# A change to a kernel

A Trainium2 kernel in raw Bass. Each change is traced through the code before it is run; then its result is given, and at the end why.

## The inputs

From the reference program:

~~~python
kernel_name = 'mk_macaron_d1_jaxref_r8_9536fc'
_drawn_inputs = setup_inputs
def setup_inputs(seed: int=0):
    np.random.seed(seed)
    _w = jnp.asarray
    def _L0_attn_setup():
        import jax, jax.numpy as jnp
        import numpy as np
        B, T, D, S = (8, 512, 256, 128)
        def _layernorm(x, gamma, beta, eps=1e-05):
            mu = jnp.mean(x, axis=-1, keepdims=True)
            var = jnp.var(x, axis=-1, keepdims=True)
            return (x - mu) * jax.lax.rsqrt(var + eps) * gamma + beta
        key = jax.random.key(seed)
        ks = jax.random.split(key, 9)
        sd = 0.02
        return {'x': jax.random.normal(ks[0], (B, T, D), dtype=jnp.float32), 'gamma': jnp.ones((D,), dtype=jnp.float32), 'beta': jnp.zeros((D,), dtype=jnp.float32), 'W_in': jax.random.normal(ks[1], (D, 3 * S), dtype=jnp.float32) * sd, 'b_in': jnp.zeros((3 * S,), dtype=jnp.float32), 'W_out': jax.random.normal(ks[2], (S, D), dtype=jnp.float32) * sd, 'b_out': jnp.zeros((D,), dtype=jnp.float32), 'W_skip': jax.random.normal(ks[3], (D, D), dtype=jnp.float32) * sd, 'b_skip': jnp.zeros((D,), dtype=jnp.float32)}
    _L0_attn_in = _L0_attn_setup()
    def _L0_ffn_setup():
        import jax, jax.numpy as jnp
        import numpy as np
        import math
        N_EMBD = 256
        N_HEAD = 16
        HEAD_DIM = N_EMBD // N_HEAD
        B, T = (2, 256)
        key = jax.random.key(seed)
        k1, k2, k3 = jax.random.split(key, 3)
        x = jax.random.normal(k1, (B, T, N_EMBD), dtype=jnp.float32)
        W_gate = jax.random.normal(k2, (N_HEAD, N_EMBD), dtype=jnp.float32) * 0.02
        W_qkv = jax.random.normal(k3, (3 * N_EMBD, N_EMBD), dtype=jnp.float32) * 0.02
        return {'x': x, 'W_gate': W_gate, 'W_qkv': W_qkv}
    _L0_ffn_in = _L0_ffn_setup()
    _d = {'L0_attn_x': _L0_attn_in['x'], 'L0_attn_gamma': _L0_attn_in['gamma'], 'L0_attn_beta': _L0_attn_in['beta'], 'L0_attn_W_in': _L0_attn_in['W_in'], 'L0_attn_b_in': _L0_attn_in['b_in'], 'L0_attn_W_out': _L0_attn_in['W_out'], 'L0_attn_b_out': _L0_attn_in['b_out'], 'L0_attn_W_skip': _L0_attn_in['W_skip'], 'L0_attn_b_skip': _L0_attn_in['b_skip'], 'L0_ffn_W_gate': _L0_ffn_in['W_gate'], 'L0_ffn_W_qkv': _L0_ffn_in['W_qkv']}
    _x0 = _d['L0_attn_x']
    _d['L0_attn_x'] = jax.random.normal(jax.random.fold_in(jax.random.key(seed), 1), (1, 2048, 256), dtype=_x0.dtype)
    del _x0
    return _d
def setup_inputs(seed=0):
    import zlib
    import numpy as np
    out = dict(_drawn_inputs(seed))
    spreads = {'L0_attn_gamma': (1.0, 0.6),
     'L0_attn_beta': (0.0, 0.8),
     'L0_attn_b_in': (0.0, 0.8),
     'L0_attn_b_out': (0.0, 0.1),
     'L0_attn_b_skip': (0.0, 0.1)}
    factors = {'L0_attn_W_in': 3.771,
     'L0_attn_W_out': 3.696,
     'L0_ffn_W_gate': 4.967,
     'L0_ffn_W_qkv': 4.142}
    for name, (base, spread) in spreads.items():
        noise = np.random.default_rng([zlib.crc32(name.encode()), seed]).standard_normal(out[name].shape)
        drawn = base * np.exp(spread * noise) if base else spread * noise
        out[name] = jnp.asarray(drawn.astype(out[name].dtype))
    for name, factor in factors.items():
        out[name] = (out[name] * factor).astype(out[name].dtype)
    return out
~~~

## The kernel

This version passes the check below. Parts that the changes do not touch are left out, as marked.

~~~python
import concourse.bass as bass
from concourse import mybir
from contextlib import ExitStack
T = 2048
D = 256
H = 16
HD = D // H
S = 128
P = 128
EPS = 1e-5
NT = T // P
QW = 512
NCH = T // QW
TC = QW // P
GH = 4
NG = H // GH
NU = NCH * NG
UW = GH * QW
DC = D // P
VW = 32
LAG = 2
RING = 3
TAIL = 3
SCALE = 1.0 / HD ** 0.5
NEG = -1e30
Q_PART = (0, 0, 1, 1, 2, 0)
K_PART = (0, 1, 0, 1, 0, 2)
KQ = HD * len(Q_PART)
KM = KQ + 2
def key_tiles(c):
    return TC * (c + 1)
def slots(c):
    return 2 * key_tiles(c)
def max_banks(c):
    return GH * TC * c + 1 + 2 * GH + GH // 2
def before(of, c):
    return NG * sum(of(i) for i in range(c))
KT_ALL, SLOT_ALL, MB_ALL = (before(f, NCH) for f in (key_tiles, slots, max_banks))
def max_pieces(c):
    banks = []
    for hh in range(GH):
        for i in range(TC):
            for cc in range(c):
                banks.append([(hh, i, cc * QW, QW, 0, cc)])
    k0 = c * QW
    banks.append([(hh, 0, k0, P, P * hh, c) for hh in range(GH)])
    for hh in range(GH):
        banks.append([(hh, 2, k0, 3 * P, 0, c)])
        banks.append([(hh, 3, k0, 4 * P, 0, c)])
        if hh % 2:
            banks.append([(h, 1, k0, 2 * P, 2 * P * (h % 2), c) for h in (hh - 1, hh)])
    assert len(banks) == max_banks(c)
    return banks
def spread(steps, fills, tail):
    out, total, done, put = [], sum(s[2] for s in steps), 0, 0
    n = max(0, fills - tail)
    for s in steps:
        out.append(s)
        done += s[2]
        while put < n and put < n * done / total:
            out.append(("max", put, 0))
            put += 1
    while put < fills:
        out.append(("max", put, 0))
        put += 1
    return out
def unit_steps(c, mc, with_row):
    steps = []
    n = key_tiles(c)
    for j in range(n):
        w = QW - P * (j if j < TC else 0)
        steps.append(("qk", (j, 0), 2 * w))
        steps.append(("qk", (j, 1), 2 * w))
        if j:
            steps.append(("pv", j - 1, 4 * w))
        if j == 1 and with_row:
            steps.append(("row", None, 0))
    steps.append(("pv", n - 1, 4 * P))
    return spread(steps, 0 if mc is None else max_banks(mc), TAIL)
def ring(steps):
    return [a if kind == "max" else kind for kind, a, _ in steps if kind in ("max", "row")]
def key_tile(c, j):
    return (TC * c + j, j) if j < TC else (j - TC, 0)
def ahead(l, c, hf):
    if hf == 0:
        return l, c, LAG
    if c < NCH - 1:
        return l, c + 1, 0
    return (l + 1, 0, 0) if l == 0 else None
def pair_steps(l, c, hf, last):
    nxt = ahead(l, c, hf)
    return unit_steps(c, nxt and nxt[1], not last)
def pairs():
    return [(2 * NCH * l + 2 * c + hf, l, c, hf) for l in range(2) for c in range(NCH) for hf in range(2)]
def side_work():
    side = {b: [] for b in range(4 * NCH)}
    side[0] = [("norm", 0, 0), ("turn", 0, 0), ("norm", 0, 1), ("heads", 0, 0), ("turn", 0, 1),
               ("keys", 0, 0), ("heads", 0, 1), ("norm", 0, 2), ("keys", 0, 1)]
    side[1] += [("turn", 0, 2), ("heads", 0, 2), ("norm", 0, 3)]
    side[2] += [("keys", 0, 2)]
    side[3] += [("turn", 0, 3), ("heads", 0, 3)]
    side[3] += [("norms", 0, 0)]
    side[4] += [("keys", 0, 3)]
    for c in range(NCH):
        at = side[2 * c + 4]
        at += [("turns", 0, c)]
        if c:
            at += [("turn", 1, c - 1)]
        at += [("gates", 0, c)]
        if c < NCH - 1:
            at += [("norms", 0, c + 1)]
        if c:
            at += [("heads", 1, c - 1)]
        at += [("branch", 0, c), ("norm", 1, c)]
        if c:
            side[2 * c + 5] += [("keys", 1, c - 1)]
    last = NCH - 1
    side[2 * last + 6] += [("turn", 1, last), ("heads", 1, last)]
    side[2 * last + 7] += [("keys", 1, last)]
    return side
SIDE = side_work()
ORDER = [s for b in sorted(SIDE) for s in SIDE[b]]
def norm_number(l, c):
    n = 0
    for kind, ll, cc in ORDER:
        if kind == "norm":
            if (ll, cc) == (l, c):
                return n
            n += 1
        elif kind == "norms":
            n += 2
    raise ValueError(l, c)
def branch_number(c):
    n = 0
    for kind, _, cc in ORDER:
        if kind == "norms":
            if cc == c:
                return n
            n += 2
        n += kind == "norm"
    raise ValueError(c)
def macaron_block(nc, x, gamma, beta, w_in, b_in, w_out, b_out, w_skip, b_skip, w_gate, w_qkv, out):
    f32, bf16 = mybir.dt.float32, mybir.dt.bfloat16
    ALU, ACT, AX = mybir.AluOpType, mybir.ActivationFunctionType, mybir.AxisListType.X
    q_scratch = nc.dram_tensor("q_scratch", (2 * NCH, 3, DC, P, QW), bf16, kind="Internal").ap()
    ctx = ExitStack()
    with ctx:
        def sb(name, shape, dt=f32):
            return ctx.enter_context(nc.sbuf_tensor(name, shape, dt))
        def pb(name, shape, dt=f32):
            return ctx.enter_context(nc.psum_tensor(name, shape, dt))
        def sem(name):
            return ctx.enter_context(nc.semaphore(name))
        x_sb = sb("x_sb", [P, NT, D])
# ... lines 155 to 167 left out
        ident = sb("ident", [P, P])
# ... lines 169 to 204 left out
        o_sb = sb("o_sb", [P, QW])
        rec = sb("rec", [P, GH * TC])
        y_att = sb("y_att", [P, GH * TC, HD])
# ... lines 208 to 218 left out
        ps_o = pb("ps_o", [P, QW])
        ps_m = ps_x[2]
        ps_ob = ps_o[:, 0:QW // 2].bitcast(bf16)
        def as_rows(bank):
            return bank[0:2 * GH * TC, 0:P // 2].bitcast(bf16)
# ... lines 224 to 267 left out
        s_oe = sem("s_oe")
        s_ot = sem("s_ot")
        s_rc = sem("s_rc")
        s_ya = sem("s_ya")
        s_xa = sem("s_xa")
# ... lines 273 to 286 left out
        def bands(c):
            return x_sb[:, TC * c:TC * c + TC, :]
        @block.sync
        def _(sp):
            for c in range(NCH):
                sp.dma_start(bands(c), x[0, c * QW:(c + 1) * QW, :].rearrange("(t p) d -> p t d", p=P))\
                    .then_inc(s_xld[c], 16)
            sp.dma_start(w_in_sb[:, :, :], w_in.rearrange("(a p) e -> p a e", p=P)).then_inc(s_wld[1], 16)
            sp.dma_start(w_skip_sb[:, :, :], w_skip.rearrange("(a p) e -> p a e", p=P)).then_inc(s_wld[1], 16)
            sp.dma_start(w_out_sb[:, :], w_out).then_inc(s_wld[1], 16)
            sp.dma_start(gamma_c[:, :], gamma.rearrange("(a p) -> p a", p=P),
                         allow_slow_non_contiguous=True).then_inc(s_wld[2], 16)
            sp.dma_start(beta_c[:, :], beta.rearrange("(a p) -> p a", p=P),
                         allow_slow_non_contiguous=True).then_inc(s_wld[2], 16)
            sp.dma_start(b_in_c[:, :], b_in.rearrange("(a p) -> p a", p=P),
                         allow_slow_non_contiguous=True).then_inc(s_wld[2], 16)
            sp.dma_start(b_out_r[:, :], b_out.partition_broadcast(P)).then_inc(s_wld[3], 16)
            sp.dma_start(b_skip_r[:, :], b_skip.partition_broadcast(P)).then_inc(s_wld[3], 16)
            def heads(l, c):
                n = NCH * l + c
                sp.wait_ge(s_q3, 2 * n + 2)
                sp.dma_start(q_scratch[n].rearrange("a b p t -> p a b t"), q_part[:, :, :, :])\
                    .then_inc(s_qw, 16)
                sp.wait_ge(s_qw, 16 * (n + 1))
                for r, part in enumerate(Q_PART):
                    for b in range(DC):
                        w = UW * NG // DC
                        o = c * UW * NG + b * w
                        sp.dma_start(
                            q_t[HD * r:HD * r + HD, o:o + w].rearrange("p (h t) -> p h t", t=QW),
                            q_scratch[n, part, b].rearrange("(h d) t -> d h t", d=HD),
                        ).then_inc(s_qt[r], 16)
            def rows_of_maxima(l, v):
                sp.wait_ge(s_mr, v + (NU * l + 1))
                sp.dma_start(q_t[KQ:KM, bass.ds(v * UW, UW)], m_row[:, :]).then_inc(s_md, 16)
            for b, l, c, hf in pairs():
                for kind, ll, cc in SIDE[b]:
                    if kind == "heads":
                        heads(ll, cc)
                if b == 0:
                    rows_of_maxima(0, 0)
                v = NG * c + 2 * hf + 1
                rows_of_maxima(l, v)
                if v + 1 < NU:
                    rows_of_maxima(l, v + 1)
                elif l == 0:
                    rows_of_maxima(1, 0)
                if l == 1 and hf == 1:
                    sp.wait_ge(s_xa, 1 + NU + NG * (c + 1))
                    sp.dma_start(out[0, c * QW:(c + 1) * QW, :].rearrange("(t p) d -> p t d", p=P),
                                 bands(c)).then_inc(s_out, 16)
            sp.wait_ge(s_out, 16 * NCH)
        @block.gpsimd
        def _(pool):
            g = nc.gpsimd
            n_own = [0]
            def own(ins):
                n_own[0] += 1
                ins.then_inc(s_pch, 1)
                pool.wait_ge(s_pch, n_own[0])
            pool.sem_inc(s_xa, 1)
            pool.sem_inc(s_md, 16)
# ... lines 349 to 360 left out
            own(g.memset(v_l[:, :, :, :], 0.0))
            g.memset(v_l[:, :, :, HD:HD + 1], 2.0).then_inc(s_const, 1)
            pool.wait_ge(s_wld[2], 48)
            own(g.tensor_scalar(b_half[:, :], b_in_c[:, 0:1], 0.5, None, ALU.mult))
            pool.wait_ge(s_wld[3], 32)
            g.tensor_tensor(b_sum[:, :], b_out_r[:, :], b_skip_r[:, :], op=ALU.add).then_inc(s_bsum, 1)
            pool.wait_ge(s_const, 1)
            pool.wait_ge(s_bsum, 1)
            def rstd_of(k):
                pool.wait_ge(s_var, k + 1)
                own(g.tensor_scalar(var[:, :], mv[:, :, 1], EPS, None, ALU.add))
                g.tensor_tensor(rstd[:, :], var[:, :], half[:, :], op=ALU.pow).then_inc(s_std, 1)
            def heads(l, c):
                n = NCH * l + c
                for b in range(DC):
                    pool.wait_ge(s_q2, 2 * n + b + 1)
                    g.tensor_tensor(q_part[:, 2, b, :], q_rest[:, b, :], q_part[:, 1, b, :],
                                    op=ALU.subtract).then_inc(s_q3, 1)
                pool.wait_ge(s_k1, n + 1)
                g.tensor_tensor(k_rest[:, :, :], kv[:, :, 0:HD], k_rows[:, :, 0:HD], op=ALU.subtract)\
                    .then_inc(s_kr, 1)
                pool.wait_ge(s_kr, n + 1)
                pool.wait_ge(s_k2, n + 1)
                g.tensor_tensor(k_rows[:, :, KQ - HD:KQ], k_rest[:, :, :], k_rows[:, :, HD:2 * HD],
                                op=ALU.subtract).then_inc(s_krow, 1)
            def unit(l, c, hf, it):
                un = NU * l + NG * c + 2 * hf + it
                for j in range(TC):
                    for hp in range(2):
                        pool.wait_ge(s_exp, it * slots(c) + (SLOT_ALL * l + before(slots, c) + 2 * hf * slots(c)
                                                             + 2 * j + hp + 3))
                        g.tensor_tensor(pace[:, 2 * j + hp:2 * j + hp + 1], half[:, 0:1], half[:, 0:1], op=ALU.add)
                        pr = probs[:, j % 2, 2 * hp:2 * hp + 2, P * j:P * j + P]
                        g.affine_select(out=pr, in_=pr, compare_op=ALU.is_ge, fill=0.0, base=0,
                                        pattern=[[0, 2], [1, P]], channel_multiplier=-1).then_inc(s_msk, 1)
                pool.wait_ge(s_ya, un + 2)
                xs = x_sb[:, TC * c:TC * c + TC, bass.ds(it * GH * HD + 2 * hf * GH * HD, GH * HD)]
                g.tensor_tensor(xs, xs, y_att[:, :, :].rearrange("p (i h) d -> p i (h d)", h=GH),
                                op=ALU.add).then_inc(s_xa, 1)
            def norm(l, c):
                rstd_of(norm_number(l, c))
            def norms(l, c):
                k = branch_number(c)
                rstd_of(k)
                rstd_of(k + 1)
            def turns(l, c):
                pool.wait_ge(s_ln, branch_number(c) + 1)
                g.tensor_tensor(bands(c), bands(c), b_sum[:, :].unsqueeze(1).to_broadcast([P, TC, D]),
                                op=ALU.add).then_inc(s_xb, 1)
            def gates(l, c):
                pool.wait_ge(s_al, c + 1)
                if c:
                    pool.wait_ge(s_h, c)
                g.tensor_scalar(keep[:, :], th[:, :], -0.5, 0.5, ALU.mult, ALU.add)
                g.tensor_scalar(alpha[:, :], th[:, :], 0.5, 0.5, ALU.mult, ALU.add).then_inc(s_kp, 1)
                pool.wait_ge(s_h, c + 1)
                pool.wait_ge(s_tc, c + 1)
                if c:
                    pool.wait_ge(s_rp, 2 * c)
                g.tensor_tensor(y_rec[:, :], hst[:, c % 2, :], tc_sb[:, :], op=ALU.mult).then_inc(s_yr, 1)
            work = {"norm": norm, "norms": norms, "turns": turns, "heads": heads, "gates": gates}
            for b, l, c, hf in pairs():
                for kind, ll, cc in SIDE[b]:
                    if kind in work:
                        work[kind](ll, cc)
                with pool.Fori(0, 2) as it:
                    unit(l, c, hf, it)
        @block.scalar
        def _(act):
            a = nc.scalar
            act.sem_inc(s_exp, 2)
            act.sem_inc(s_oe, 1)
            act.dma_start(wqkv_n[:, :, :], w_qkv.rearrange("(r p) d -> p r d", p=P)).then_inc(s_wld[0], 16)
            act.dma_start(wg_n[:, :], w_gate).then_inc(s_wld[0], 16)
            for r in range(6):
                act.wait_ge(s_wt, r + 1)
# ... lines 437 to 441 left out
            def turn(l, c):
                k = norm_number(l, c)
                n = NCH * l + c
                act.wait_ge(s_tp, k + 1)
                if n:
                    act.wait_ge(s_qp, 2 * n)
                a.activation(ut[:, 0, :], ps_s[0][:, 0, :], ACT.Copy).then_inc(s_ta, 1)
            def heads(l, c):
                n = NCH * l + c
                act.wait_ge(s_gd, n + 1)
                a.activation(ge[:, :, :], gd[:, :, :], ACT.Exp).then_inc(s_ge, 1)
# ... lines 453 to 469 left out
            def keys(l, c):
                act.wait_ge(s_ktp, NCH * l + c + 1)
                a.activation(k_tl[:, l, c * QW:(c + 1) * QW], ps_ob, ACT.Copy).then_inc(s_kt, 1)
            def row(l, v, bank):
                act.wait_ge(s_mt, v + (NU * l + 2))
                act.wait_ge(s_md, 16 * v + (16 * NU * l + 16))
                a.activation(m_row[:, :], as_rows(bank), ACT.Copy).then_inc(s_mr, 1)
            def unit(l, c, hf, it, with_row):
                s0 = SLOT_ALL * l + before(slots, c) + 2 * hf * slots(c)
                k0 = KT_ALL * l + before(key_tiles, c) + 2 * hf * key_tiles(c)
                uses = ring(pair_steps(l, c, hf, not with_row))
                for j in range(key_tiles(c)):
                    i = key_tile(c, j)[1]
                    for hp in range(2):
                        act.wait_ge(s_qk, it * slots(c) + (s0 + 2 * j + hp + 1))
                        if hp == 0:
                            act.wait_ge(s_pv, it * key_tiles(c) + (k0 + j + 1))
                        a.activation(probs[:, j % 2, 2 * hp:2 * hp + 2, P * i:QW],
                                     ps_s[hp][:, :, P * i:QW], ACT.Exp, scale=SCALE).then_inc(s_exp, 1)
                    if j == 2 and with_row:
                        row(l, it + (NG * c + 2 * hf + 1), ps_x[uses.index("row") % RING])
                act.wait_ge(s_pv, it * key_tiles(c) + (k0 + key_tiles(c) + 2))
                a.activation(o_sb[:, :], ps_o[:, :], ACT.Copy).then_inc(s_oe, 1)
            def turns(l, c):
                k = branch_number(c)
                act.wait_ge(s_tp, k + 1)
                if c:
                    act.wait_ge(s_rp, 2 * c)
                a.activation(g_xt[:, 0, :], ps_s[0][:, 0, :], ACT.Copy).then_inc(s_ta, 1)
                act.wait_ge(s_tp, k + 2)
                if c == 0:
                    act.wait_ge(s_wld[2], 48)
                else:
                    act.wait_ge(s_gp, 3 * c)
                a.activation(u2t[:, 0, :], ps_s[1][:, 0, :], ACT.Identity, scale=gamma_c[:, 0:1],
                             bias=beta_c[:, 0:1]).then_inc(s_ta, 1)
            def gates(l, c):
                act.wait_ge(s_gp, 3 * c + 1)
                if c:
                    act.wait_ge(s_kp, c)
                else:
                    act.wait_ge(s_bsum, 1)
                a.activation(th[:, :], ps_x[0][:, :], ACT.Tanh, bias=b_half[:, 0:1], scale=0.5)\
                    .then_inc(s_al, 1)
                act.wait_ge(s_gp, 3 * c + 3)
                if c:
                    act.wait_ge(s_yr, c)
                a.activation(tc_sb[:, :], ps_m[:, :], ACT.Tanh, bias=b_in_c[:, 2:3]).then_inc(s_tc, 1)
# ... lines 518 to 531 left out
        def _(dve):
# ... lines 533 to 536 left out
            def own(ins):
                n_own[0] += 1
                ins.then_inc(s_dch, 1)
                dve.wait_ge(s_dch, n_own[0])
# ... lines 541 to 553 left out
            def norm(l, c):
                n = NCH * l + c
                if l == 0:
                    dve.wait_ge(s_xld[c], 16)
                else:
                    dve.wait_ge(s_x2, 2 * c + 2)
                if n:
                    dve.wait_ge(s_tp, norm_number(*divmod(n - 1, NCH)) + 1)
                layer_norm(norm_number(l, c), bands(c), u)
            def turn(l, c):
                n = NCH * l + c
                dve.wait_ge(s_tp, norm_number(l, c) + 1)
                if n:
                    dve.wait_ge(s_qp, 2 * n)
                v_.tensor_copy(ut[:, 1, :], ps_s[0][:, 1, :]).then_inc(s_tb, 1)
            def heads(l, c):
# ... lines 570 to 588 left out
                for t in range(TC):
                    m = TC * n + t
                    dve.wait_ge(s_kvp, m + 1)
                    w = pick[:, t, :, :].rearrange("p a h -> p (a h)")
                    v_.tensor_tensor(prod[:, :].rearrange("p (g d) -> p g d", d=HD),
                                     ps_x[t % 2][:, :].rearrange("p (g d) -> p g d", d=HD),
                                     w.unsqueeze(2).to_broadcast([P, 2 * H, HD]), op=ALU.mult)\
                        .then_inc(s_kvr, 1)
                    dve.wait_ge(s_kvr, m + 1)
                    last = v_.tensor_reduce(kv[:, t, :].rearrange("p (a d) -> p a d", a=2),
                                            prod[:, :].rearrange("p (a h d) -> p a d h", a=2, h=H),
                                            axis=AX, op=ALU.add)
                    if t < TC - 1:
                        own(last)
                    else:
                        last.then_inc(s_kv, 1)
                        dve.wait_ge(s_kv, n + 1)
                    if t % 2 == 0:
                        b = t // 2
                        dve.wait_ge(s_q1, 2 * n + b + 1)
                        if n:
                            dve.wait_ge(s_q3, 2 * n)
                        v_.tensor_tensor(q_rest[:, b, :], ps_s[1][:, b, :], q_part[:, 0, b, :],
                                         op=ALU.subtract).then_inc(s_qr, 1)
            mxp_h = mxp[:, :, :].rearrange("p (h i) c -> p h i c", h=GH)
            def maxima(l, mc, mg0, it, uses):
                b0 = MB_ALL * l + before(max_banks, mc) + mg0 * max_banks(mc)
                for r, n in enumerate(uses):
                    if n == "row":
                        continue
                    dve.wait_ge(s_xmm, it * max_banks(mc) + (b0 + n + 1))
                    hh, i, _, w, _, piece = max_pieces(mc)[n][0]
                    heads = len(max_pieces(mc)[n])
                    v_.tensor_reduce(mxp_h[:, hh:hh + heads, i, piece],
                                     ps_x[r % RING][:, 0:heads * w].rearrange("p (h k) -> p h k", k=w),
                                     axis=AX, op=ALU.max).then_inc(s_xrd, 1)
            def join(l, mc, mg0, it):
                nv = NU * l + NG * mc + mg0
                b0 = MB_ALL * l + before(max_banks, mc) + mg0 * max_banks(mc)
                dve.wait_ge(s_xrd, it * max_banks(mc) + (b0 + max_banks(mc) + 2))
                v_.tensor_reduce(mxf[:, :], mxp[:, :, 0:mc + 1], axis=AX, op=ALU.max).then_inc(s_c1, 1)
                dve.wait_ge(s_c1, it + (nv + 1))
                dve.wait_ge(s_mt, it + (nv + 1))
                v_.tensor_copy(mx2[:, 0:GH * TC], mxf[:, :]).then_inc(s_c2, 1)
                dve.wait_ge(s_c2, it + (nv + 1))
                v_.tensor_tensor(mx2[:, GH * TC:], mxf[:, :], mx2[:, 0:GH * TC], op=ALU.subtract)\
                    .then_inc(s_mx, 1)
                dve.wait_ge(s_mx, it + (nv + 1))
            def unit(l, c, hf, it, last):
                un = NU * l + NG * c + 2 * hf
                nxt = ahead(l, c, hf)
                if nxt:
                    maxima(*nxt, it, ring(pair_steps(l, c, hf, last)))
                    join(*nxt, it)
                dve.wait_ge(s_ot, it + (un + 1))
                o = ps_o[:, :].rearrange("p (g e) -> p g e", e=VW)
                v_.reciprocal(rec[:, :], o[:, :, HD]).then_inc(s_rc, 1)
                dve.wait_ge(s_rc, it + (un + 1))
                dve.wait_ge(s_xa, it + (un + 1))
                v_.tensor_tensor(y_att[:, :, :], o[:, :, 0:HD],
                                 rec[:, :].unsqueeze(2).to_broadcast([P, GH * TC, HD]), op=ALU.mult)\
                    .then_inc(s_ya, 1)
                dve.wait_ge(s_ya, it + (un + 2))
            def norms(l, c):
                k = branch_number(c)
                dve.wait_ge(s_xa, 1 + NG * (c + 1))
                if c:
                    dve.wait_ge(s_tp, branch_number(c - 1) + 2)
                layer_norm(k, bands(c), u1)
                layer_norm(k + 1, u1, u2)
            def turns(l, c):
                k = branch_number(c)
                dve.wait_ge(s_tp, k + 1)
                if c:
                    dve.wait_ge(s_rp, 2 * c)
                v_.tensor_copy(g_xt[:, 1, :], ps_s[0][:, 1, :]).then_inc(s_tb, 1)
                dve.wait_ge(s_tp, k + 2)
                if c == 0:
                    dve.wait_ge(s_wld[2], 48)
                else:
                    dve.wait_ge(s_gp, 3 * c)
                v_.tensor_scalar(u2t[:, 1, :], ps_s[1][:, 1, :], gamma_c[:, 1:2], beta_c[:, 1:2],
                                 ALU.mult, ALU.add).then_inc(s_tb, 1)
            def gates(l, c):
                dve.wait_ge(s_kp, c + 1)
                dve.wait_ge(s_gp, 3 * c + 2)
                v_.scalar_tensor_tensor(inp[:, :], ps_x[1][:, :], b_in_c[:, 1:2], alpha[:, :],
                                        ALU.add, ALU.mult).then_inc(s_in, 1)
                dve.wait_ge(s_in, c + 1)
                h0 = hst[:, (c - 1) % 2, QW - 1:QW] if c else 0.0
                if c:
                    dve.wait_ge(s_yr, c)
                v_.tensor_tensor_scan(hst[:, c % 2, :], keep[:, :], inp[:, :], h0, ALU.mult, ALU.add)\
                    .then_inc(s_h, 1)
                dve.wait_ge(s_h, c + 1)
            def branch(l, c):
                dve.wait_ge(s_xb, c + 1)
                for i in range(2):
                    dve.wait_ge(s_rp, 2 * c + i + 1)
                    xs = x_sb[:, TC * c + 2 * i:TC * c + 2 * i + 2, :].rearrange("p t d -> p (t d)")
                    v_.tensor_tensor(xs, ps_s[0][:, i, :], xs, op=ALU.add).then_inc(s_x2, 1)
            work = {"norm": norm, "turn": turn, "heads": heads, "norms": norms, "turns": turns,
                    "gates": gates, "branch": branch}
            for b, l, c, hf in pairs():
                for kind, ll, cc in SIDE[b]:
                    if kind in work:
                        work[kind](ll, cc)
                if b == 0:
                    for g0 in range(LAG):
                        maxima(0, 0, g0, 0, range(max_banks(0)))
                        join(0, 0, g0, 0)
                if ahead(l, c, hf):
                    with dve.Fori(0, 2) as it:
                        unit(l, c, hf, it, False)
                else:
                    unit(l, c, hf, 0, False)
                    unit(l, c, hf, 1, True)
        @block.tensor
        def _(pe):
            mm, tr = nc.tensor.matmul, nc.tensor.transpose
            pe.sem_inc(s_pv, 2)
            pe.sem_inc(s_mt, 1)
            pe.wait_ge(s_const, 1)
            pe.wait_ge(s_wld[0], 32)
            for r in range(6):
                if r >= 2:
                    pe.wait_ge(s_wte, r - 1)
                for dc in range(DC):
                    last = tr(ps_s[r % 2][:, dc, 0:P], wqkv_n[:, r, dc * P:(dc + 1) * P], ident[:, :])
                last.then_inc(s_wt, 1)
            for dc in range(DC):
                last = tr(ps_x[0][:, dc * H:(dc + 1) * H], wg_n[:, dc * P:(dc + 1) * P], ident[0:H, 0:H])
            last.then_inc(s_wt, 1)
            pe.wait_ge(s_wte, 7)
            def transpose_rows(k, src, dst):
                pe.wait_ge(s_ln, k + 1)
                if k:
                    pe.wait_ge(s_ta, k)
                    pe.wait_ge(s_tb, k)
                for dc in range(DC):
                    for t in range(TC):
                        last = tr(dst[:, dc, t * P:(t + 1) * P], src[:, t, dc * P:(dc + 1) * P], ident[:, :])
                last.then_inc(s_tp, 1)
            def turn(l, c):
                transpose_rows(norm_number(l, c), u, ps_s[0])
# ... lines 734 to 761 left out
            def keys(l, c):
                n = NCH * l + c
                pe.wait_ge(s_krow, n + 1)
                if n:
                    pe.wait_ge(s_kt, n)
                for t in range(TC):
                    last = tr(ps_ob[:, t * P:(t + 1) * P], k_rows[:, t, :], ident_b[:, :])
                last.then_inc(s_ktp, 1)
            def max_bank(l, mc, mg0, it, n, bank):
                k_t = k_tl[:, l, :]
                for hh, i, key, w, col, piece in max_pieces(mc)[n]:
                    diag = piece == mc
                    q0 = it * UW + ((NG * mc + mg0) * UW + hh * QW + i * P)
                    last = mm(bank[:, col:col + w], q_t[0:KQ, bass.ds(q0, P)], k_t[0:KQ, key:key + w],
                              start=True, stop=not diag)
                    if diag:
                        last = mm(bank[:, col + w - P:col + w], ident_b[:, :], mask_qk[:, :],
                                  start=False, stop=True)
                last.then_inc(s_xmm, 1)
            def unit(l, c, hf, it, with_row):
                u_loc = NG * c + 2 * hf
                un = NU * l + u_loc
                s0 = SLOT_ALL * l + before(slots, c) + 2 * hf * slots(c)
                nxt = ahead(l, c, hf)
                if nxt:
                    ml, mc, mg0 = nxt
                    per = max_banks(mc)
                    b0 = MB_ALL * ml + before(max_banks, mc) + mg0 * per
                else:
                    per, b0 = 0, MB_ALL * 2
                steps = pair_steps(l, c, hf, not with_row)
                k_t, v_sb = k_tl[:, l, :], v_l[:, l, :, :]
                uses = ring(steps)
                pe.wait_ge(s_md, it * 16 + 16 * (un + 2))
                r = 0
                for kind, arg, _ in steps:
                    if kind == "qk":
                        j, hp = arg
                        kt, i = key_tile(c, j)
                        pe.wait_ge(s_exp, it * slots(c) + (s0 + 2 * j + hp + 1))
                        for hh in range(2):
                            q0 = it * UW + (u_loc * UW + (2 * hp + hh) * QW + P * i)
                            last = mm(ps_s[hp][:, hh, P * i:QW], k_t[0:KM, kt * P:(kt + 1) * P],
                                      q_t[0:KM, bass.ds(q0, QW - P * i)], start=True, stop=True)
                        last.then_inc(s_qk, 1)
                    elif kind == "pv":
                        j = arg
                        kt, i = key_tile(c, j)
                        if j < TC:
                            pe.wait_ge(s_msk, it * 2 * TC + (2 * TC * un + 2 * j + 2))
                        else:
                            pe.wait_ge(s_exp, it * slots(c) + (s0 + 2 * j + 4))
                        if j == 0:
                            pe.wait_ge(s_ya, it + (un + 1))
                        for hh in range(GH):
                            last = mm(ps_o[VW * hh:VW * hh + VW, P * i:QW], v_sb[:, kt, :],
                                      probs[:, j % 2, hh, P * i:QW], start=j == 0, stop=j == key_tiles(c) - 1)
                        last.then_inc(s_pv, 1)
                    else:
                        if r < RING:
                            pe.wait_ge(s_xrd, it * per + (b0 + 2))
                        elif uses[r - RING] == "row":
                            pe.wait_ge(s_mr, it + (un + 2))
                        else:
                            pe.wait_ge(s_xrd, it * per + (b0 + uses[r - RING] + 3))
                        if kind == "row":
                            pe.wait_ge(s_mx, it + (un + 2))
                            tr(as_rows(ps_x[r % RING]), mx2[:, :], ident_b[:, :]).then_inc(s_mt, 1)
                        else:
                            max_bank(ml, mc, mg0, it, arg, ps_x[r % RING])
                        r += 1
                pe.wait_ge(s_oe, it + (un + 2))
                if with_row:
                    pe.wait_ge(s_mr, it + (un + 2))
                for i in range(TC):
                    last = tr(ps_o[:, i * P:(i + 1) * P], o_sb[:, i * P:(i + 1) * P], ident[:, :])
                last.then_inc(s_ot, 1)
            def turns(l, c):
                k = branch_number(c)
                transpose_rows(k, u1, ps_s[0])
                transpose_rows(k + 1, u2, ps_s[1])
            def gates(l, c):
                k = branch_number(c)
                pe.wait_ge(s_ta, k + 2)
                pe.wait_ge(s_tb, k + 2)
                if c == 0:
                    pe.wait_ge(s_wld[1], 48)
                for b, bank in enumerate((ps_x[0], ps_x[1], ps_m)):
                    for dc in range(DC):
                        last = mm(bank[:, :], w_in_sb[:, dc, b * S:(b + 1) * S], u2t[:, dc, :],
                                  start=dc == 0, stop=dc == DC - 1)
                    last.then_inc(s_gp, 1)
            def gates_read(c):
                pe.wait_ge(s_al, c + 1)
                pe.wait_ge(s_in, c + 1)
                pe.wait_ge(s_tc, c + 1)
            def branch(l, c):
                pe.wait_ge(s_yr, c + 1)
                for t in range(TC):
                    o = ps_s[0][:, t // 2, (t % 2) * D:(t % 2 + 1) * D]
                    mm(o, y_rec[:, t * P:(t + 1) * P], w_out_sb[:, :], start=True, stop=False)
                    mm(o, g_xt[:, 0, t * P:(t + 1) * P], w_skip_sb[:, 0, :], start=False, stop=False)
                    last = mm(o, g_xt[:, 1, t * P:(t + 1) * P], w_skip_sb[:, 1, :], start=False, stop=True)
                    if t % 2:
                        last.then_inc(s_rp, 1)
            def leave(kind, l, c):
                n = NCH * l + c
                if kind in ("turn", "turns"):
                    k = norm_number(l, c) if kind == "turn" else branch_number(c) + 1
                    pe.wait_ge(s_ta, k + 1)
                    pe.wait_ge(s_tb, k + 1)
                elif kind == "heads":
                    pe.wait_ge(s_gd, n + 1)
                    pe.wait_ge(s_kvr, TC * (n + 1))
                    pe.wait_ge(s_qr, 2 * (n + 1))
                elif kind == "keys":
                    pe.wait_ge(s_kt, n + 1)
                elif kind == "gates":
                    gates_read(c)
                elif kind == "branch":
                    pe.wait_ge(s_x2, 2 * c + 2)
            work = {"turn": turn, "heads": heads, "keys": keys, "turns": turns, "gates": gates,
                    "branch": branch}
            for b, l, c, hf in pairs():
                if any(kind in work for kind, _, _ in SIDE[b]) and b:
                    un = NU * l + NG * c + 2 * hf
                    s0 = SLOT_ALL * l + before(slots, c) + 2 * hf * slots(c)
                    pe.wait_ge(s_exp, s0 + 2)
                    if any(kind == "keys" for kind, _, _ in SIDE[b]):
                        pe.wait_ge(s_ya, un + 1)
                    nxt = ahead(l, c, hf)
                    if nxt:
                        ml, mc, mg0 = nxt
                        pe.wait_ge(s_xrd, MB_ALL * ml + before(max_banks, mc) + mg0 * max_banks(mc) + 2)
                done = []
                for kind, ll, cc in SIDE[b]:
                    if kind in work:
                        if kind == "heads":
                            for k2, _, c2 in done:
                                if k2 == "gates":
                                    gates_read(c2)
                        work[kind](ll, cc)
                        done.append((kind, ll, cc))
                for kind, ll, cc in done:
                    leave(kind, ll, cc)
                nxt = ahead(l, c, hf)
                if b == 0:
                    for r in range(len(Q_PART)):
                        pe.wait_ge(s_qt[r], 16 * DC)
                    for g0 in range(LAG):
                        for n in range(max_banks(0)):
                            pe.wait_ge(s_xrd, g0 * max_banks(0) + 2 + max(0, n + 1 - RING))
                            max_bank(0, 0, g0, 0, n, ps_x[n % RING])
                    pe.wait_ge(s_mx, 1)
                    pe.wait_ge(s_xrd, LAG * max_banks(0) + 2)
                    tr(as_rows(ps_x[max_banks(0) % RING]), mx2[:, :], ident_b[:, :]).then_inc(s_mt, 1)
                    pe.wait_ge(s_mr, 1)
                if nxt and nxt[2] == 0:
                    n = NCH * nxt[0] + nxt[1]
                    pe.wait_ge(s_kt, n + 1)
                    for r in range(len(Q_PART)):
                        pe.wait_ge(s_qt[r], 16 * DC * (n + 1))
                if nxt:
                    with pe.Fori(0, 2) as it:
                        unit(l, c, hf, it, True)
                else:
                    unit(l, c, hf, 0, True)
                    unit(l, c, hf, 1, False)
_INS = ['L0_attn_x', 'L0_attn_gamma', 'L0_attn_beta', 'L0_attn_W_in', 'L0_attn_b_in', 'L0_attn_W_out',
        'L0_attn_b_out', 'L0_attn_W_skip', 'L0_attn_b_skip', 'L0_ffn_W_gate', 'L0_ffn_W_qkv']
_OUTS = [((1, T, D), 'float32')]
def kernel(**inputs):
    import numpy as _np
    import concourse.bacc as _bacc
    from concourse import mybir as _mybir
    from concourse.bass_utils import run_bass_kernel_spmd as _run
    nc = _bacc.Bacc("TRN2", target_bir_lowering=False, num_devices=1)
    arrays, args = {}, []
    for name in _INS:
        a = _np.ascontiguousarray(inputs[name])
        arrays[f"in_{name}_dram"] = a
        args.append(nc.dram_tensor(f"in_{name}_dram", a.shape, _mybir.dt.from_np(a.dtype), kind="ExternalInput").ap())
    for i, (shape, dtype) in enumerate(_OUTS):
        dt = _mybir.dt.from_np(_np.dtype(dtype))
        args.append(nc.dram_tensor(f"out_{i}_dram", shape, dt, kind="ExternalOutput").ap())
    macaron_block(nc, *args)
    r = _run(nc, [arrays], core_ids=[0])
    got = tuple(r.results[0][f"out_{i}_dram"] for i in range(len(_OUTS)))
    return got[0]
~~~

## The check

Each version is built for the chip and then run in the instruction-level simulator with its race detector on. The run must end, and the outputs must be finite and agree with the reference within bounds. A version can fail by a data race, a semaphore race, a deadlock, NaN or inf, wrong values, a read of memory that it has not written, or a refusal by the build. The simulator fills memory that was never written with NaN and refuses most reads of bytes that still belong to an earlier tile.

## Change 1, to the kernel above

~~~diff
--- before.py
+++ after.py
@@ -71,6 +71,8 @@
         w = QW - P * (j if j < TC else 0)
         steps.append(("qk", (j, 0), 2 * w))
         steps.append(("qk", (j, 1), 2 * w))
+        if j == 0:
+            steps.append(("finish", None, 0))
         if j:
             steps.append(("pv", j - 1, 4 * w))
         if j == 1 and with_row:
@@ -79,6 +81,14 @@
     return spread(steps, 0 if mc is None else max_banks(mc), TAIL)
 def ring(steps):
     return [a if kind == "max" else kind for kind, a, _ in steps if kind in ("max", "row")]
+def banks_by_finish(steps):
+    early, late, r, passed = [], [], 0, False
+    for kind, a, _ in steps:
+        if kind == "max":
+            (late if passed else early).append((r, a))
+        passed = passed or kind == "finish"
+        r += kind in ("max", "row")
+    return early, late
 def key_tile(c, j):
     return (TC * c + j, j) if j < TC else (j - TC, 0)
 def ahead(l, c, hf):
@@ -107,11 +117,11 @@
         if c:
             at += [("turn", 1, c - 1)]
         at += [("gates", 0, c)]
-        if c < NCH - 1:
-            at += [("norms", 0, c + 1)]
         if c:
             at += [("heads", 1, c - 1)]
         at += [("branch", 0, c), ("norm", 1, c)]
+        if c < NCH - 1:
+            side[2 * c + 5] += [("norms", 0, c + 1)]
         if c:
             side[2 * c + 5] += [("keys", 1, c - 1)]
     last = NCH - 1
@@ -383,7 +393,13 @@
                 pool.wait_ge(s_k2, n + 1)
                 g.tensor_tensor(k_rows[:, :, KQ - HD:KQ], k_rest[:, :, :], k_rows[:, :, HD:2 * HD],
                                 op=ALU.subtract).then_inc(s_krow, 1)
-            def unit(l, c, hf, it):
+            def add_outputs(l, c, hf, it):
+                pool.wait_ge(s_ya, it + (NU * l + NG * c + 2 * hf + 1))
+                t0, dt, g0, dg = (TC * c, 0, 1, 1) if hf else (TC * ((c - 1) % NCH), TC * (1 if c else 1 - NCH), NG - 1, 1 - NG)
+                xs = x_sb[:, bass.ds(it * dt + t0, TC), bass.ds(it * (dg * GH * HD) + g0 * GH * HD, GH * HD)]
+                g.tensor_tensor(xs, xs, y_att[:, :, :].rearrange("p (i h) d -> p i (h d)", h=GH),
+                                op=ALU.add).then_inc(s_xa, 1)
+            def unit(l, c, hf, it, first):
                 un = NU * l + NG * c + 2 * hf + it
                 for j in range(TC):
                     for hp in range(2):
@@ -393,10 +409,8 @@
                         pr = probs[:, j % 2, 2 * hp:2 * hp + 2, P * j:P * j + P]
                         g.affine_select(out=pr, in_=pr, compare_op=ALU.is_ge, fill=0.0, base=0,
                                         pattern=[[0, 2], [1, P]], channel_multiplier=-1).then_inc(s_msk, 1)
-                pool.wait_ge(s_ya, un + 2)
-                xs = x_sb[:, TC * c:TC * c + TC, bass.ds(it * GH * HD + 2 * hf * GH * HD, GH * HD)]
-                g.tensor_tensor(xs, xs, y_att[:, :, :].rearrange("p (i h) d -> p i (h d)", h=GH),
-                                op=ALU.add).then_inc(s_xa, 1)
+                    if j == 0 and not first:
+                        add_outputs(l, c, hf, it)
             def norm(l, c):
                 rstd_of(norm_number(l, c))
             def norms(l, c):
@@ -423,8 +437,13 @@
                 for kind, ll, cc in SIDE[b]:
                     if kind in work:
                         work[kind](ll, cc)
-                with pool.Fori(0, 2) as it:
-                    unit(l, c, hf, it)
+                if b == 0:
+                    unit(l, c, hf, 0, True)
+                    unit(l, c, hf, 1, False)
+                else:
+                    with pool.Fori(0, 2) as it:
+                        unit(l, c, hf, it, False)
+            add_outputs(2, 0, 0, 0)
         @block.scalar
         def _(act):
             a = nc.scalar
@@ -613,9 +632,7 @@
             mxp_h = mxp[:, :, :].rearrange("p (h i) c -> p h i c", h=GH)
             def maxima(l, mc, mg0, it, uses):
                 b0 = MB_ALL * l + before(max_banks, mc) + mg0 * max_banks(mc)
-                for r, n in enumerate(uses):
-                    if n == "row":
-                        continue
+                for r, n in uses:
                     dve.wait_ge(s_xmm, it * max_banks(mc) + (b0 + n + 1))
                     hh, i, _, w, _, piece = max_pieces(mc)[n][0]
                     heads = len(max_pieces(mc)[n])
@@ -634,21 +651,27 @@
                 v_.tensor_tensor(mx2[:, GH * TC:], mxf[:, :], mx2[:, 0:GH * TC], op=ALU.subtract)\
                     .then_inc(s_mx, 1)
                 dve.wait_ge(s_mx, it + (nv + 1))
-            def unit(l, c, hf, it, last):
-                un = NU * l + NG * c + 2 * hf
-                nxt = ahead(l, c, hf)
-                if nxt:
-                    maxima(*nxt, it, ring(pair_steps(l, c, hf, last)))
-                    join(*nxt, it)
-                dve.wait_ge(s_ot, it + (un + 1))
+            def finish(un, it):
+                dve.wait_ge(s_ot, it + un)
                 o = ps_o[:, :].rearrange("p (g e) -> p g e", e=VW)
                 v_.reciprocal(rec[:, :], o[:, :, HD]).then_inc(s_rc, 1)
-                dve.wait_ge(s_rc, it + (un + 1))
-                dve.wait_ge(s_xa, it + (un + 1))
+                dve.wait_ge(s_rc, it + un)
+                dve.wait_ge(s_xa, it + un)
                 v_.tensor_tensor(y_att[:, :, :], o[:, :, 0:HD],
                                  rec[:, :].unsqueeze(2).to_broadcast([P, GH * TC, HD]), op=ALU.mult)\
                     .then_inc(s_ya, 1)
-                dve.wait_ge(s_ya, it + (un + 2))
+                dve.wait_ge(s_ya, it + (un + 1))
+            def unit(l, c, hf, it, first, last):
+                un = NU * l + NG * c + 2 * hf
+                nxt = ahead(l, c, hf)
+                early, late = banks_by_finish(pair_steps(l, c, hf, last))
+                if nxt:
+                    maxima(*nxt, it, early)
+                if not first:
+                    finish(un, it)
+                if nxt:
+                    maxima(*nxt, it, late)
+                    join(*nxt, it)
             def norms(l, c):
                 k = branch_number(c)
                 dve.wait_ge(s_xa, 1 + NG * (c + 1))
@@ -695,14 +718,15 @@
                         work[kind](ll, cc)
                 if b == 0:
                     for g0 in range(LAG):
-                        maxima(0, 0, g0, 0, range(max_banks(0)))
+                        maxima(0, 0, g0, 0, list(enumerate(range(max_banks(0)))))
                         join(0, 0, g0, 0)
-                if ahead(l, c, hf):
+                if b == 0 or not ahead(l, c, hf):
+                    unit(l, c, hf, 0, b == 0, False)
+                    unit(l, c, hf, 1, False, b > 0)
+                else:
                     with dve.Fori(0, 2) as it:
-                        unit(l, c, hf, it, False)
-                else:
-                    unit(l, c, hf, 0, False)
-                    unit(l, c, hf, 1, True)
+                        unit(l, c, hf, it, False, False)
+            finish(2 * NU, 0)
         @block.tensor
         def _(pe):
             mm, tr = nc.tensor.matmul, nc.tensor.transpose
@@ -778,7 +802,12 @@
                         last = mm(bank[:, col + w - P:col + w], ident_b[:, :], mask_qk[:, :],
                                   start=False, stop=True)
                 last.then_inc(s_xmm, 1)
-            def unit(l, c, hf, it, with_row):
+            def finish(un, it):
+                pe.wait_ge(s_oe, it + (un + 1))
+                for i in range(TC):
+                    last = tr(ps_o[:, i * P:(i + 1) * P], o_sb[:, i * P:(i + 1) * P], ident[:, :])
+                last.then_inc(s_ot, 1)
+            def unit(l, c, hf, it, first, with_row):
                 u_loc = NG * c + 2 * hf
                 un = NU * l + u_loc
                 s0 = SLOT_ALL * l + before(slots, c) + 2 * hf * slots(c)
@@ -817,6 +846,9 @@
                             last = mm(ps_o[VW * hh:VW * hh + VW, P * i:QW], v_sb[:, kt, :],
                                       probs[:, j % 2, hh, P * i:QW], start=j == 0, stop=j == key_tiles(c) - 1)
                         last.then_inc(s_pv, 1)
+                    elif kind == "finish":
+                        if not first:
+                            finish(un, it)
                     else:
                         if r < RING:
                             pe.wait_ge(s_xrd, it * per + (b0 + 2))
@@ -830,12 +862,8 @@
                         else:
                             max_bank(ml, mc, mg0, it, arg, ps_x[r % RING])
                         r += 1
-                pe.wait_ge(s_oe, it + (un + 2))
                 if with_row:
                     pe.wait_ge(s_mr, it + (un + 2))
-                for i in range(TC):
-                    last = tr(ps_o[:, i * P:(i + 1) * P], o_sb[:, i * P:(i + 1) * P], ident[:, :])
-                last.then_inc(s_ot, 1)
             def turns(l, c):
                 k = branch_number(c)
                 transpose_rows(k, u1, ps_s[0])
@@ -888,7 +916,7 @@
                     s0 = SLOT_ALL * l + before(slots, c) + 2 * hf * slots(c)
                     pe.wait_ge(s_exp, s0 + 2)
                     if any(kind == "keys" for kind, _, _ in SIDE[b]):
-                        pe.wait_ge(s_ya, un + 1)
+                        pe.wait_ge(s_oe, un + 1)
                     nxt = ahead(l, c, hf)
                     if nxt:
                         ml, mc, mg0 = nxt
@@ -921,12 +949,13 @@
                     pe.wait_ge(s_kt, n + 1)
                     for r in range(len(Q_PART)):
                         pe.wait_ge(s_qt[r], 16 * DC * (n + 1))
-                if nxt:
+                if b == 0 or not nxt:
+                    unit(l, c, hf, 0, b == 0, True)
+                    unit(l, c, hf, 1, False, b == 0)
+                else:
                     with pe.Fori(0, 2) as it:
-                        unit(l, c, hf, it, True)
-                else:
-                    unit(l, c, hf, 0, True)
-                    unit(l, c, hf, 1, False)
+                        unit(l, c, hf, it, False, True)
+            finish(2 * NU, 0)
 _INS = ['L0_attn_x', 'L0_attn_gamma', 'L0_attn_beta', 'L0_attn_W_in', 'L0_attn_b_in', 'L0_attn_W_out',
         'L0_attn_b_out', 'L0_attn_W_skip', 'L0_attn_b_skip', 'L0_ffn_W_gate', 'L0_ffn_W_qkv']
 _OUTS = [((1, T, D), 'float32')]
~~~

### Trace

1. The hunks in order.
- `unit_steps` gains a zero-weight step `("finish", None, 0)` after both qk steps of j=0. PE and DVE use it.
- `banks_by_finish` is new. It splits the (ring index, bank number) pairs over `ps_x` into early and late.
- `side_work` moves `("norms", 0, c + 1)` from `side[2c+4]` to `side[2c+5]`. This touches the order of `u`, `u1`, `u2`, and the numbers that `norm_number` and `branch_number` give for `s_ln`, `s_tp`, `s_ta`, `s_tb`, `s_var`.
- Pool: `add_outputs` touches `x_sb`, `y_att`, `s_ya`, `s_xa`, and now runs one unit late, after the j=0 masks. Block 0 is unrolled and there is a last call after the loop.
- DVE: `maxima` takes pairs. `finish` touches `ps_o`, `rec`, `y_att`, `s_ot`, `s_rc`, `s_xa`, `s_ya`, between early and late maxima. Block 0 is unrolled.
- PE: `finish` touches `ps_o`, `o_sb`, `s_oe`, `s_ot`, and moves into the next unit. The keys guard changes from `s_ya` to `s_oe`.

2. Do the shifted counts of `finish` agree? Let U be the global unit number. `act.sem_inc(s_oe, 1)` plus one per unit gives U+1 after unit U-1. PE waits `s_oe, it + (un + 1)` = U+1. The transposes raise `s_ot` to U, and DVE waits `it + un` = U. For `y_att`, `s_xa` starts at 1 and is U after the add of unit U-2, which is what DVE waits for. `s_ya` would reach U+1 if it starts at 1, as the old pair of waits `un+1` and `un+2` implies (its initial increment is on an unprinted line). pv j=0 of unit U waits `s_ya` >= U+1, so it cannot overwrite `ps_o` before DVE has read it. At the end U=32: PE waits 33 on `s_oe`, DVE waits 32 on `s_ot`, Pool waits 33 on `s_ya`. All are reachable.

3. Can the new place of `finish` block itself? PE in unit U issues qk(0,0), qk(0,1), early max banks, then waits for ACT's `o_sb` copy of unit U-1. ACT's copy waits only on `s_pv` of unit U-1, already issued. Early max banks may wait for `s_xrd`, and DVE reads exactly those banks before its own `finish`. The `finish` weight is 0, so no bank is put between it and qk(0,1) out of turn; `banks_by_finish` increments `r` for "max" and "row" just as PE does. No cycle here.

4. Is `o_sb` overwritten while PE reads it? ACT writes it after all pvs of unit U, and the transposes of unit U-1 precede these in the PE stream. The Trainium skill's TensorE page says matmuls start and complete in program order, so the `s_pv` wait covers the reads.

5. Pool addresses. hf=1: it=0 gives group 1, it=1 gives group 2, same c. hf=0: it=0 gives band c-1, group 3; it=1 gives 3-3 = group 0 of band c. For c=0, `t0`=12 and `dt`=-12, giving 12 and then 0. The final `add_outputs(2, 0, 0, 0)` gives band 12..15, group 3, which is unit 31. All correct. Two register-held offsets with negative factors are used inside the Fori; whether the builder takes these is not settled by printed lines, but nothing in them leaves the tensor.

6. Unrolled calls. PE block 0: `(0, True, True)`, `(1, False, True)`; last block: `(0, False, True)`, `(1, False, False)`. DVE block 0: `(True, False)`, `(False, False)`; last: `(False, False)`, `(False, True)`. With row and last agree on both engines.

7. Does the keys guard lose something? `s_oe >= un+1` says ACT has copied `ps_o` of unit un-1. The DVE read of unit un-2's rows preceded pv 0 of unit un-1. After keys, `leave` waits `s_kt`, and only then come the `finish` transposes. Closed by that `s_kt` wait.

8. Do norms come late enough for the delayed adds? norms(0,0) is in block 3 and waits `s_xa` >= 5, the add of unit 3, which Pool makes in unit 4 (block 2). norms(0,1) now in block 5 needs unit 7, added in unit 8 (block 4). norms(0,3) in block 9 needs unit 15, added in unit 16. This is satisfied.

9. Now the numbers. New `ORDER`, normalisations only: norm(0,0)=0, norm(0,1)=1, norm(0,2)=2, norm(0,3)=3; side[3] norms(0,0)=4,5; side[4] `("norm", 1, 0)`=6; side[5] norms(0,1)=7,8; side[6] norm(1,1)=9; side[7] norms(0,2)=10,11. Before the change side[4] held norms(0,1)=6,7 ahead of norm(1,0)=8. Does the transposing order follow the new numbering? side[6] is built with c=1: `at += [("turns", 0, c)]` first, then `at += [("turn", 1, c - 1)]`. So turns(0,1), numbers 7 and 8, precedes turn(1,0), number 6. No earlier list holds turn(1,0): side[4] has keys(0,3), turns(0,0), gates, branch, norm(1,0), and side[5] has only norms(0,1).

10. What do the waits say? PE reaches turns(0,1) in block 6: `transpose_rows(k, u1, ps_s[0])` with k=7. It waits `s_ln` >= 8, which DVE can supply in order, then `pe.wait_ge(s_ta, k)`, which is 7, and `pe.wait_ge(s_tb, k)`, also 7. The increments of `s_ta` so far: turn(0,0) to turn(0,3) give 4, turns(0,0) gives 2; total 6. The old numbering asked for k=6 at this point, which equals the count.

11. Can a seventh increment come from elsewhere? ACT in block 6 goes to turns(0,1) first and waits `s_tp, k + 1` = 8, but `s_tp` is 6 because only `transpose_rows` increments it in the printed code and PE is stuck before the transposes. DVE turns(0,1) likewise waits `s_tp` >= 8 for its `s_tb` increment. PE waits for ACT and DVE, both wait for PE. Even one stray starting increment on an unprinted line would leave ACT at `s_tp` >= 8 with only 7, while PE's k=8 call then asks for `s_ta` >= 8. The cycle stands on every schedule.

12. Is anything met before block 6? Block 4: turns(0,0) has k=4: PE waits `s_ta` >= 4 after four turns, fine; k+1=5 follows. norm(1,0), k=6, waits `s_tp` >= 4. Block 5: norms(0,1) waits `s_tp` >= branch_number(0)+2 = 6, reached in block 4. Pool takes `s_var` in the same `ORDER`, and its turns(0,1) waits `s_ln` >= 8, which is met. Other side work in blocks 1 to 5 keeps its order. SP's output DMAs belong to layer 1 and are not reached. No unordered access is found in those blocks; the inside of `layer_norm` and part of `heads` are unprinted.

13. The delayed finish itself holds in its counts and addresses. The move of norms renumbers norm(1,0) ahead of norms(0,1) while the transposes keep the opposite order. The forecast is a hang in block 6: PE on `s_ta` >= 7 with the count at 6, and ACT and DVE on `s_tp` >= 8 with 6. A builder refusal over the dynamic slices of step 5 is only possible, whereas the hang is certain.

Verdict before the run: it deadlocks (chance of passing: 3 in 100).

### Result

The version deadlocked.

~~~text
DeadlockException: Deadlock detected!
simulate(): machine quiescent with 5 timeline(s) still parked — deadlock:
  Core 0: ACT waits for PE, PE waits for ACT.
  The program has branches, so an instruction said to be still to come may never run.
  Core 0: ACT is stuck at I-2319 (EventSemaphore, just before kernel.py:517): s_tp (Sem116) is 6 and must be >= 8. PE I-10675 (Matmult, kernel.py:754) would add 1, but comes 8 instructions after I-10667, where PE is stuck; 9 more instructions would add to it.
  Core 0: PE is stuck at I-10667 (EventSemaphore, just before kernel.py:754): s_ta (Sem117) is 6 and must be >= 7. ACT I-2320 (Activation, kernel.py:517) would add 1, but comes 1 instruction after I-2319, where ACT is stuck; 9 more instructions would add to it.
  Core 0: PL is stuck at I-775 (EventSemaphore, just before kernel.py:428): s_al (Sem161) is 1 and must be >= 2. ACT I-2329 (Activation, kernel.py:531) would add 1, but comes 7 instructions after I-2319, where ACT is stuck; 2 more instructions would add to it.
  Core 0: DVE is stuck at I-5332 (EventSemaphore, just before kernel.py:687): s_tp (Sem116) is 6 and must be >= 8. PE I-10675 (Matmult, kernel.py:754) would add 1, but comes 8 instructions after I-10667, where PE is stuck; 9 more instructions would add to it.
  Core 0: SP is stuck at I-151 (DMACopy, kernel.py:318): s_q3 (Sem135) is 8 and must be >= 10. PL I-783 (TensorTensor, kernel.py:387) would add 1, but comes 5 instructions after I-775, where PL is stuck; 7 more instructions would add to it.
~~~

## Trying a fix

Steps 9 to 11 found it: block 6, PE held at `s_ta` 6 of 7, ACT and DVE at `s_tp` 6 of 8, Pool and SP behind them. Transposes must follow `ORDER`'s numbers, so `turn(1, c - 1)` must precede `turns(0, c)`; `norms` stays where the change put it.

~~~diff
--- before.py
+++ after.py
@@ -114,7 +114,7 @@
     for c in range(NCH):
         at = side[2 * c + 4]
-        at += [("turns", 0, c)]
         if c:
             at += [("turn", 1, c - 1)]
+        at += [("turns", 0, c)]
         at += [("gates", 0, c)]
         if c:
~~~

Transposes now run 6, then 7 and 8 in block 6; 9 to 11 in block 8; 12 to 14 in block 10; 15 in block 12. Every `s_ta`, `s_tb` and `s_tp` wait matches. PE `gates` waits `s_ta` and `s_tb` at `k + 2` before `heads` reuses `ps_s`. The left-out lines of `heads` and `layer_norm`, and later blocks that never ran, remain the risk; a pass is likely. Chance of passing: 85 in 100.

The patched version passed the check.

The pass confirms the order of transposes in blocks 6, 8 and 10 and, in the simulator, the later blocks that the first run never reached; the patched version was not run on a chip. The patch cures the fault with no added wait and keeps the late `finish` and the moved `norms`. It gives up only the old place of `turns` ahead of `turn`. Moving `norm(1, c)` behind `norms` in `side[2 * c + 5]` would also match the numbers, untested.

## Why change 1 failed

The rule comes from the code: transposition number k, counted from 0, waits for k earlier copies on each of `s_ta` and `s_tb`, and its own copies wait for `s_tp` at k + 1, so transposes must run in the order in which `ORDER` numbers their normalisations. Before the change `norms(0, c + 1)` stood ahead of `norm(1, c)`, which matched `turns` ahead of `turn`. A chip would hang too, since the waits as written form a cycle; the Trainium skill's page on debugging hangs lists unsatisfiable semaphore waits as a cause.

The trace in hindsight. The forecast was right, and by the real cause: steps 9 to 11 decided it. Step 2 rested on an unprinted starting increment of `s_ya`. Step 5 left open whether the builder takes the register-held slices with negative factors; the failing version was built and ran, which settles that the build accepts them. The patched version keeps the delayed finish and passed, so its counts and addresses hold in the simulator. The trace named no second fault, and none showed.

To carry over. When a schedule entry moves and semaphore targets are computed from its position in the list, renumber every entry and check that each engine consumes them in that same order, here normalisations against their transposes.
